# A change to a kernel

A Trainium2 kernel in raw Bass. Each change is traced through the code before it is run; then its result is given, and at the end why.

## The inputs

From the reference program:

~~~python
kernel_name = 'mk_adj_resnorm_d4_adj_r2_85d72c'
~~~

The reference program's inputs, by name, type and shape:

~~~text
x: float32 [8, 1024, 128]
adj: float32 [1024, 1024]
L0_gnn_g_w: float32 [257]
L0_gnn_g_b: float32 []
L0_gnn_weight: float32 [128, 128]
L0_gnn_bias: float32 [128]
L1_gnn_w: float32 [128, 128]
L1_gnn_a_src: float32 [128]
L1_gnn_a_dst: float32 [128]
L2_gnn_Theta1: float32 [640, 128]
L2_gnn_bias: float32 [128]
L3_gnn_weight_1: float32 [128, 128, 7]
~~~

## The kernel

This version passes the check below. Parts that the changes do not touch are left out, as marked.

~~~python
from contextlib import ExitStack
import concourse.bass as bass
from concourse import mybir
ALU = mybir.AluOpType
ACT = mybir.ActivationFunctionType
F32 = mybir.dt.float32
F32R = mybir.dt.float32r
BF16 = mybir.dt.bfloat16
P = 128
S = 2
EPS = 1e-5
SLOPE = 0.2
FAR = -1e30
def gnn_kernel(
# ... lines 15 to 20 left out
    b_rel: bass.AP,
# ... lines 22 to 24 left out
    theta: bass.AP,
# ... lines 26 to 28 left out
):
    B, N, D = x.shape
    NB = N // P
    PAIRS = B // S
    K_CHEB = theta.shape[0] // D
    K_CONV = w_conv.shape[2]
    assert D == P and w_att.shape == (D, D) and K_CHEB == 5 and K_CONV == 7 and NB == 8
    x_v = x.rearrange("(q s) (ib p) d -> q s p ib d", s=S, p=P)
    out_v = out.rearrange("(q s) (ib p) d -> q s p ib d", s=S, p=P)
    adj_v = adj.rearrange("(nb p) w -> nb p w", p=P)
    adj_c = adj.rearrange("(nb p) (wb c) -> wb p nb c", p=P, c=P)
    early = nc.dram_tensor("after_relation", (B, N, D), F32, kind="Internal").ap()
    early_v = early.rearrange("(q s) (ib p) d -> q s p ib d", s=S, p=P)
    mid = nc.dram_tensor("after_attention", (B, N, D), F32, kind="Internal").ap()
    mid_v = mid.rearrange("(q s) (ib p) d -> q s p ib d", s=S, p=P)
    dst_row = nc.dram_tensor("dst_row", (S, N), F32, kind="Internal").ap()
    shift_row = nc.dram_tensor("shift_row", (S, 2, N), F32, kind="Internal").ap()
    def wait(eng, sem, value):
        if not isinstance(value, int) or value > 0:
            eng.wait_ge(sem, value)
    ctx = ExitStack()
    with ctx:
        def sb(name, shape, dt=F32, c=ctx):
            return c.enter_context(nc.sbuf_tensor(name, shape, dt))
        def psum(name, shape, c=ctx):
            return c.enter_context(nc.psum_tensor(name, shape, F32))
        def sem(name, c=ctx):
            return c.enter_context(nc.semaphore(name))
        at_hi = sb("at_hi", [P, NB, N], F32R)
        at_lo = sb("at_lo", [P, NB, N], F32R)
        ident = sb("ident", [P, P])
        eps_t = sb("eps_t", [P, S * NB])
        half_t = sb("half_t", [P, S * NB])
# ... lines 62 to 69 stand in the diff
            w1 = sb("w1", [P, D + 2], F32, c12)
# ... lines 71 to 77 stand in the diff
                att_w_t = sb("att_w_t", [P, D], F32, c)
                a_sd = sb("a_sd", [P, 2], F32, c)
                tp = psum("tp", [P, 4, 512], c)
                tw = psum("tw", [P, 512], c)
                td = psum("td", [P, 512], c)
                adj_in = [sem(f"adj_in{n}", c) for n in range(NB)]
                w_in = sem("w_in", c)
                g_in = sem("g_in", c)
                att_in = sem("att_in", c)
                zeroed = sem("zeroed", c)
                made = sem("made", c)
                t_ready = sem("t_ready", c)
                hi_done = sem("hi_done", c)
                lo_done = sem("lo_done", c)
                wt_ready = sem("wt_ready", c)
                wt_done = sem("wt_done", c)
                wsd_ready = sem("wsd_ready", c)
                block = c.enter_context(nc.Block())
                @block.sync
                def _(sp):
                    for n in range(NB):
                        sp.dma_start(a_in[:, n, :], adj_v[n]).then_inc(adj_in[n], 16)
                    for s in range(S):
                        sp.dma_start(xin[:, :, s, :], x_v[0, s]).then_inc(x_in[s], 16)
                    sp.dma_start(w0[:, 0:D], w_rel).then_inc(w_in, 16)
                    col = g_w.rearrange("(n a) -> n a", a=1)
                    sp.dma_start(w0[:, D:D + 1], col[D:2 * D, :]).then_inc(w_in, 16)
# ... lines 105 to 121 stand in the diff
                @block.tensor
                def _(pe):
                    pe.wait_ge(made, 1)
                    pe.wait_ge(att_in, 64)
                    nc.tensor.transpose(tw[:, 0:P], w1[:, 0:D], ident[:]).then_inc(wt_ready, 1)
                    for h in range(2):
                        for jb in range(NB):
                            u = h * NB + jb
                            if u >= 4:
                                pe.wait_ge(lo_done, u - 3)
                            for k in range(4):
                                ib = h * 4 + k
                                if jb == 0:
                                    pe.wait_ge(adj_in[ib], 16)
                                last = nc.tensor.transpose(tp[:, u % 4, k * P:(k + 1) * P],
                                                           a_in[:, ib, jb * P:(jb + 1) * P], ident[:])
                            last.then_inc(t_ready, 1)
                    pe.wait_ge(wt_done, 1)
                    nc.tensor.matmul(td[:, 0:2], att_w_t[:], a_sd[:], start=True, stop=True).then_inc(wsd_ready, 1)
                @block.scalar
                def _(act):
                    act.dma_start(w1[:, 0:D], w_att).then_inc(att_in, 16)
# ... lines 144 to 147 left out
                    nc.scalar.activation(att_w_t[:], tw[:, 0:P], ACT.Copy).then_inc(wt_done, 1)
                    for u in range(2 * NB):
                        h, jb = u // NB, u % NB
                        act.wait_ge(t_ready, u + 1)
                        nc.scalar.activation(at_hi[:, jb, h * 512:(h + 1) * 512], tp[:, u % 4, :],
                                             ACT.Copy).then_inc(hi_done, 1)
                    act.wait_ge(wsd_ready, 1)
                    nc.scalar.activation(w1[:, D:D + 2], td[:, 0:2], ACT.Copy)
                @block.vector
                def _(dve):
                    def mask(n):
                        dve.wait_ge(adj_in[n], 16)
                        nc.vector.tensor_scalar(mask_n[:, n, :], a_in[:, n, :], 0.0, FAR, ALU.is_le, ALU.mult)
                    for n in range(NB // 2):
                        mask(n)
                    for u in range(2 * NB):
# ... lines 164 to 168 left out
                        nc.vector.tensor_tensor(at_lo[:, jb, half], tp[:, u % 4, :],
                                                at_hi[:, jb, half].bitcast(F32), ALU.subtract).then_inc(lo_done, 1)
            with ExitStack() as c:
# ... lines 172 to 181 left out
                row = sb("row", [P, S, D], F32, c)
# ... lines 183 to 198 left out
                e_sd = sb("e_sd", [P, S, NB, 2], F32, c)
                e_d2 = sb("e_d2", [P, S, NB], F32, c)
                e_d8 = sb("e_d8", [P, S, NB], F32, c)
# ... lines 202 to 210 left out
                RING = 5
# ... lines 212 to 216 left out
                U_T, U_V, U_S, U_Y, U_H = 0, 4, 10, 11, 19
# ... lines 218 to 229 left out
                stored = [sem(f"stored{s}", c) for s in range(S)]
                x1_in = [sem(f"x1_in{s}", c) for s in range(S)]
                dst_out = sem("dst_out", c)
                dst_in = sem("dst_in", c)
# ... lines 234 to 250 left out
                def _(sp):
                    def dst_to_row(p, s):
                        sp.wait_ge(freed["a"], p * REL["a"] + order[U_H + 5 * s + 4])
                        sp.dma_start(dst_row[s].rearrange("(ib p) -> p ib", p=P), e_sd[:, s, :, 1],
                                     allow_slow_non_contiguous=True).then_inc(dst_out, 16)
                    def spread_dst(p, s):
                        sp.wait_ge(dst_out, p * (16 * S) + (16 * s + 16))
                        sp.dma_start(dst_bc[:], dst_row[s].partition_broadcast(P)).then_inc(dst_in, 16)
# ... lines 259 to 263 left out
                    def spread_shift(p, s):
                        sp.wait_ge(shift_out, p * (32 * S) + (32 * s + 32))
                        for k in range(2):
                            sp.dma_start(shift_bc[:, s, k, :],
                                         shift_row[s, k].partition_broadcast(P)).then_inc(shift_in[s], 16)
                    def store(p, s):
                        sp.wait_ge(x2_ready[s], p + 1)
                        sp.dma_start(mid_v[p, s], x1[:, s, :, :]).then_inc(stored[s], 16)
# ... lines 272 to 276 left out
                    def residual(p, s):
                        wait(sp, stored[s], p * 16)
# ... lines 279 to 283 left out
                    def steady(p, more):
# ... lines 285 to 290 left out
                        spread_dst(p + 1, 0)
                        store(p, 0)
                        residual(p + 1, 0)
                        dst_to_row(p + 1, 1)
                        shift_to_row(p + 1, 0)
                        spread_dst(p + 1, 1)
                        spread_shift(p + 1, 0)
                        store(p, 1)
                        residual(p + 1, 1)
                    reload(1)
                    save(0)
                    for s in range(S):
                        residual(0, s)
                    dst_to_row(0, 0)
                    spread_dst(0, 0)
                    dst_to_row(0, 1)
                    shift_to_row(0, 0)
                    spread_dst(0, 1)
                    spread_shift(0, 0)
                    with sp.Fori(0, PAIRS - 2) as p:
                        steady(p, True)
# ... lines 312 to 317 stand in the diff
                        store(PAIRS - 1, s)
                    for s in range(S):
                        sp.wait_ge(stored[s], 16 * PAIRS)
                @block.tensor
                def _(pe):
                    def bank(p, u):
                        before = u - RING
                        if before < 0:
                            before = before + SLOTS
                            p = p - 1
                        if before == UNITS:
                            before -= RING
                        if not (isinstance(p, int) and p < 0):
                            wait(pe, freed[kinds[before]], p * REL[kinds[before]] + order[before])
                        return u % RING
                    def transposes(p, u, s, src):
                        for half in range(2):
                            if src is x0:
                                pe.wait_ge(x1_ready[s], p * 2 + (half + 1))
                            b = bank(p, u + half)
                            for k in range(4):
                                last = nc.tensor.transpose(ring[:, b, k * P:(k + 1) * P],
                                                           src[:, half * 4 + k, s, :], ident[:])
                            last.then_inc(unit_ready, 1)
                    def project(p, u, u_t, s, w):
                        wait(pe, freed["a"], p * REL["a"] + order[u_t + 1])
                        for g, (b0, n) in enumerate(GROUPS):
                            b = bank(p, u + g)
                            for k in range(n):
                                last = nc.tensor.matmul(v_view(b, n)[:, k, :], x_t[:, s, (b0 + k) * P:(b0 + k + 1) * P],
# ... lines 348 to 385 left out
                    def attend(p, s, b0, b1):
                        if b0 == 0:
                            pe.wait_ge(att_free, p * S + (s + 1))
                        for jb in range(b0, b1):
# ... lines 390 to 405 left out
                    with pe.Fori(0, PAIRS - 1) as p:
# ... lines 407 to 418 left out
                    for s in range(S):
                        attend(PAIRS - 1, s, 0, NB)
                @block.scalar
                def _(act):
                    def copy_t(p, u, s, total=False):
                        for half in range(2):
                            act.wait_ge(unit_ready, p * UNITS + (u + half + 1))
                            nc.scalar.activation(x_t[:, s, half * 512:(half + 1) * 512], ring[:, (u + half) % RING, :],
                                                 ACT.Copy,
                                                 accum_out=x_sum[:, s, half:half + 1] if total else None
                                                 ).then_inc(freed["a"], 1)
                    def relation(p):
                        for s in range(S):
                            copy_t(p, U_T + 2 * s, s, total=True)
                        for s in range(S):
                            for g, (b0, n) in enumerate(GROUPS):
                                u = U_V + 3 * s + g
                                act.wait_ge(unit_ready, p * UNITS + (u + 1))
                                src = v_view(u % RING, n)[:, :, 0:D]
                                nc.scalar.activation(v_f[:, b0:b0 + n, s, :], src, ACT.Copy)
                                nc.scalar.activation(v_hi[:, b0:b0 + n, s, :], src, ACT.Copy,
                                                     scale=w_r[:, 0:1]).then_inc(v_hi_done, 1)
                    def heads(p, s):
                        u = U_H + 5 * s
                        for g, (b0, n) in enumerate(GROUPS):
                            act.wait_ge(unit_ready, p * UNITS + (u + 2 + g + 1))
                            src = v_view((u + 2 + g) % RING, n)
                            nc.scalar.activation(h_ext[:, s, b0:b0 + n, 0:D], src[:, :, 0:D], ACT.Copy)
                            nc.scalar.activation(e_sd[:, s, b0:b0 + n, :], src[:, :, D:D + 2],
                                                 ACT.Copy).then_inc(freed["a"], 1)
# ... lines 449 to 461 left out
                    def expo(p, s, b0, b1):
                        for jb in range(b0, b1):
                            act.wait_ge(masked, p * (S * NB) + (s * NB + jb + 1))
                            nc.scalar.activation(pt[:, jb % TILES, :], pt[:, jb % TILES, :], ACT.Exp,
                                                 bias=e_d2[:, s, jb:jb + 1]).then_inc(exp_done, 1)
                    def steady(p, more):
                        expo(p, 0, 0, NB)
                        norm0(p + 1, 0)
                        copy_t(p + 1, U_H, 0)
                        expo(p, 1, 0, 1)
                        heads(p + 1, 0)
                        expo(p, 1, 1, 2)
                        norm0(p + 1, 1)
                        expo(p, 1, 2, 4)
                        norm1(p, 0)
                        copy_t(p + 1, U_H + 5, 1)
                        expo(p, 1, 4, NB)
                        heads(p + 1, 1)
                        if more:
                            relation(p + 2)
                        norm1(p, 1)
# ... lines 483 to 489 stand in the diff
                    with act.Fori(0, PAIRS - 2) as p:
                        steady(p, True)
                    steady(PAIRS - 2, False)
                    expo(PAIRS - 1, 0, 0, NB)
                    expo(PAIRS - 1, 1, 0, 4)
                    norm1(PAIRS - 1, 0)
                    expo(PAIRS - 1, 1, 4, NB)
                    norm1(PAIRS - 1, 1)
                @block.vector
                def _(dve):
                    count = [0]
                    def link(ins):
                        count[0] += 1
                        ins.then_inc(step, 1)
                        dve.wait_ge(step, count[0])
                    def restart():
                        dve.sem_clear(step)
                        count[0] = 0
                    def project(p):
                        for s in range(S):
                            for g, (b0, n) in enumerate(GROUPS):
                                u = U_V + 3 * s + g
                                src = v_view(u % RING, n)
                                dve.wait_ge(v_hi_done, p * (2 * 3) + (s * 3 + g + 1))
                                nc.vector.scalar_tensor_tensor(
                                    out=v_lo[:, b0:b0 + n, s, :], in0=src[:, :, 0:D], scalar=w_r[:, 0:1],
                                    in1=v_hi[:, b0:b0 + n, s, :].bitcast(F32), op0=ALU.mult, op1=ALU.subtract)
                                nc.vector.tensor_copy(s_j[:, b0:b0 + n, s, :], src[:, :, D + 1:D + 2]).then_inc(freed["d"], 1)
                    def sums(p):
                        dve.wait_ge(unit_ready, p * UNITS + (U_S + 1))
                        src = ring[:, U_S % RING, :].rearrange("p (k s d) -> p k s d", k=2, s=S)
# ... lines 521 to 527 stand in the diff
                    def row_sum(p, ib):
                        u = U_Y + ib
                        if ib == 0:
                            wait(dve, saved, p * (16 * S))
                        dve.wait_ge(unit_ready, p * UNITS + (u + 1))
                        nc.vector.tensor_tensor(x0[:, ib, :, :], ring[:, u % RING, 0:S * D].rearrange("p (s d) -> p s d", s=S),
                                                row[:], ALU.add).then_inc(freed["d"], 1)
                    def row_stats(p, ib):
                        dve.wait_ge(freed["d"], p * REL["d"] + order[U_Y + ib])
                        for s in range(S):
# ... lines 538 to 550 stand in the diff
                                                            in1=z_t[:, s, :], op0=ALU.mult, op1=ALU.max))
                        nc.vector.tensor_tensor(shift[:, s, 0, :], src, m_t[:, s, :], ALU.subtract)
                        nc.vector.scalar_tensor_tensor(out=shift[:, s, 1, :], in0=src, scalar=SLOPE, in1=m_t[:, s, :],
                                                       op0=ALU.mult, op1=ALU.subtract).then_inc(shift_ready, 1)
                    def leaky(p, s, jb):
                        if jb == 0:
                            dve.wait_ge(shift_in[s], p * 32 + 32)
                        dve.wait_ge(tile_free, p * (S * NB) + (s * NB + jb + 1))
                        nc.vector.scalar_tensor_tensor(out=pt[:, jb % TILES, :], in0=shift_bc[:, s, 0, :],
                                                       scalar=e_d8[:, s, jb:jb + 1], in1=shift_bc[:, s, 1, :],
                                                       op0=ALU.add, op1=ALU.max).then_inc(leaky_done, 1)
                    def mask(p, s, jb):
                        tile = pt[:, jb % TILES, :]
                        dve.wait_ge(leaky_done, p * (S * NB) + (s * NB + jb + 1))
                        nc.vector.tensor_tensor(tile, tile, mask_t[:, jb, :], ALU.add).then_inc(masked, 1)
                    def scores(p, s, b0, b1):
                        for jb in range(b0, b1 + 1):
                            if jb < b1:
                                leaky(p, s, jb)
                            if jb > b0:
                                mask(p, s, jb - 1)
                    def finish(p, s):
                        dve.wait_ge(tile_free, p * (S * NB) + (s * NB + NB + TILES))
                        dve.wait_ge(x1_in[s], p * 16 + 16)
                        for g, (b0, n) in enumerate(GROUPS):
                            src = att[:, g, 0:n * (D + 1)].rearrange("p (k c) -> p k c", c=D + 1)
                            last = nc.vector.reciprocal(r_den[:, b0:b0 + n], src[:, :, D])
                        link(last)
                        for g, (b0, n) in enumerate(GROUPS):
                            for k in range(n):
                                last = nc.vector.scalar_tensor_tensor(
                                    out=x1[:, s, b0 + k, :], in0=att[:, g, k * (D + 1):k * (D + 1) + D],
                                    scalar=r_den[:, b0 + k:b0 + k + 1], in1=x1[:, s, b0 + k, :], op0=ALU.mult, op1=ALU.add)
                        last.then_inc(att_free, 1)
                        dve.wait_ge(att_free, p * S + (s + 2))
                        for ib in range(NB):
                            last = nc.vector.bn_stats(stats1[:, ib, :], x1[:, s, ib, :])
                        last.then_inc(stats1_ready, 1)
                    project(0)
                    sums(0)
                    for ib in range(NB):
                        row_sum(0, ib)
                        row_stats(0, ib)
                    for jb in range(NB):
                        nc.vector.tensor_scalar(mask_t[:, jb, :], at_hi[:, jb, :].bitcast(F32), 0.0, FAR,
                                                ALU.is_le, ALU.mult)
                    maximum(0, 0)
                    project(1)
                    restart()
                    def steady(p, more):
                        scores(p, 0, 0, 2)
                        sums(p + 1)
                        maximum(p, 1)
                        for n in range(NB // 2):
                            leaky(p, 0, n + 2)
                            row_sum(p + 1, 2 * n)
                            mask(p, 0, n + 2)
                            row_stats(p + 1, 2 * n)
                            if n == NB // 2 - 1:
                                scores(p, 0, 6, 7)
                            row_sum(p + 1, 2 * n + 1)
                            row_stats(p + 1, 2 * n + 1)
                        scores(p, 0, 7, NB)
                        scores(p, 1, 0, 2)
                        finish(p, 0)
                        scores(p, 1, 2, NB)
                        maximum(p + 1, 0)
                        if more:
                            project(p + 2)
                        finish(p, 1)
                        restart()
                    with dve.Fori(0, PAIRS - 2) as p:
                        steady(p, True)
                    steady(PAIRS - 2, False)
                    scores(PAIRS - 1, 0, 0, 2)
                    maximum(PAIRS - 1, 1)
                    scores(PAIRS - 1, 0, 2, NB)
                    scores(PAIRS - 1, 1, 0, 2)
                    finish(PAIRS - 1, 0)
                    scores(PAIRS - 1, 1, 2, NB)
                    finish(PAIRS - 1, 1)
                @block.gpsimd
                def _(pool):
                    def link(ins):
                        ins.then_inc(pool_step, 1)
                        pool.wait_ge(pool_step, 1)
                        pool.sem_clear(pool_step)
                    def root(st, rs, nm, done):
                        tt = pool.tensor_tensor
                        tt(apart[:], st[:, :, 1], st[:, :, 4], ALU.subtract)
                        tt(within[:], st[:, :, 2], st[:, :, 5], ALU.add)
                        link(tt(means[:], st[:, :, 1], st[:, :, 4], ALU.add))
                        tt(within_e[:], within[:], four[:, 1, :], ALU.add)
                        link(tt(apart2[:], apart[:], apart[:], ALU.mult))
                        link(tt(between[:], apart2[:], four[:, 0, :], ALU.mult))
                        link(tt(dev[:], within_e[:], between[:], ALU.add))
                        link(tt(root_dev[:], dev[:], half_t[:, 0:NB], ALU.pow))
                        tt(rs, root_dev[:], four[:, 2, :], ALU.mult)
                        link(tt(m_rs[:], means[:], root_dev[:], ALU.mult))
                        tt(nm, m_rs[:], four[:, 3, :], ALU.mult).then_inc(done, 1)
# ... lines 651 to 653 left out
                            root(stats[:, s, :, :], rs0[:, s, :], nm0[:, s, :], nm0_ready)
                    def finish(p, s):
                        pool.wait_ge(stats1_ready, p * S + (s + 1))
                        root(stats1[:], rs1[:], nm1[:], nm1_ready)
                    for n, value in enumerate((D / 4, D * EPS, D ** 0.5, -D ** 0.5 / 2)):
                        last = pool.memset(four[:, n, :], value)
                    link(last)
                    relation(0)
                    with pool.Fori(0, PAIRS - 1) as p:
                        relation(p + 1)
                        for s in range(S):
                            finish(p, s)
                    for s in range(S):
                        finish(PAIRS - 1, s)
        with ExitStack() as c:
            a_hi = sb("a_hi", [P, NB, N], F32R, c)
            a_lo = sb("a_lo", [P, NB, N], F32R, c)
            STAGE = 3
            a_in = sb("a_part", [P, STAGE, NB, P], F32, c)
            xb = sb("xb", [P, NB, S, D], F32, c)
            x_t = sb("x_t3", [P, NB, S, D], F32, c)
# ... lines 675 to 681 stand in the diff
            stats = sb("stats3", [P, 2, S, 6], F32, c)
            mv = sb("mv3", [P, 2, S, 2], F32, c)
            var_e = sb("var_e3", [P, 2, S], F32, c)
            rs = sb("rs3", [P, 2, S], F32, c)
            RING = 8
            ring = psum("ring3", [P, RING, 512], c)
            HOPS = (2, 3)
            kinds, base = [], []
            for hops in HOPS:
                base.append(len(kinds))
                kinds += ["a"] * (NB // 2) + ["d"] * (NB * (1 + hops))
            UNITS = len(kinds)
            assert UNITS % RING == 0
            REL = {k: kinds.count(k) for k in "ad"}
            order = [kinds[:u + 1].count(kinds[u]) for u in range(UNITS)]
            SPLITS = NB * sum(HOPS)
# ... lines 698 to 704 stand in the diff
            bias_in = sem("bias_in", c)
            copied = sem("copied", c)
            unit_ready = sem("unit_ready3", c)
            freed = {"a": sem("freed_by_scalar3", c), "d": sem("freed_by_vector3", c)}
            split_hi = sem("split_hi", c)
            mv_ready = sem("mv_ready3", c)
            rs_ready = sem("rs_ready3", c)
            normed = sem("normed", c)
            stored = sem("stored3", c)
            step = sem("step3", c)
            pool_step = sem("pool_step3", c)
            block = c.enter_context(nc.Block())
            BLOCKS = len(HOPS) * NB
            @block.sync
            def _(sp):
# ... lines 720 to 729 stand in the diff
                    if n >= STAGE:
                        sp.wait_ge(a_lo_done, n - STAGE + 1)
                    sp.dma_start(a_in[:, n % STAGE, :, :], adj_c[n]).then_inc(adj_in[n % STAGE], 16)
                with sp.Fori(0, PAIRS - 1) as q:
# ... lines 734 to 741 stand in the diff
                    before = u - RING
                    if before < 0:
                        before, q = before + UNITS, q - 1
                    if not (isinstance(q, int) and q < 0):
                        wait(pe, freed[kinds[before]], q * REL[kinds[before]] + order[before])
                    return u % RING
                def times_w(q, b, ib, w, start):
                    for s in range(S):
                        last = nc.tensor.matmul(ring[:, b, s * D:(s + 1) * D], x_t[:, ib, s, :], w,
                                                start=start, stop=(start or s == S - 1))
                    return last
                def layer(q, n, src, a_h, a_l, w):
                    u = base[n]
                    def transposes(t):
                        if n == 0 and t == 0:
                            pe.wait_ge(mid_in, q * (16 * S) + 16 * S)
                        if n == 1:
                            pe.wait_ge(normed, q * BLOCKS + (2 * t + 2))
                        b = bank(q, u + t)
                        for k in range(2):
                            for s in range(S):
                                last = nc.tensor.transpose(ring[:, b, (k * S + s) * P:(k * S + s + 1) * P],
                                                           src[:, 2 * t + k, s, :], ident[:])
# ... lines 765 to 768 left out
                    if isinstance(q, int) and q == 0:
                        pe.wait_ge((w2_ready, w3_ready)[n], 1)
# ... lines 771 to 773 left out
                        b = bank(q, u + ib)
                        times_w(q, b, ib, w[:, 0, :], True).then_inc(unit_ready, 1)
                    for hop in range(HOPS[n]):
                        u += NB
                        for ib in range(NB):
                            if isinstance(q, int) and q == 0 and n == 0 and hop == 0:
                                pe.wait_ge(a_lo_done, ib + 1)
                            b = bank(q, u + ib)
                            for jb in range(NB):
                                if ib == 0:
                                    wait(pe, freed["d"], q * REL["d"] + order[u - NB + jb])
                                for k, (a, z) in enumerate(((a_h, z_hi), (a_h, z_lo), (a_l, z_hi))):
                                    nc.tensor.matmul(ring[:, b, 0:S * D], a[:, jb, ib * P:(ib + 1) * P],
                                                     z[:, hop % 2, jb, :, :].rearrange("p s d -> p (s d)"),
                                                     start=(jb == 0 and k == 0), stop=False)
                            times_w(q, b, ib, w[:, hop + 1, :], False).then_inc(unit_ready, 1)
                def pair(q):
                    layer(q, 0, xin, a_hi, a_lo, w2)
                    layer(q, 1, xb, at_hi, at_lo, w3)
                pair(0)
                with pe.Fori(1, PAIRS) as q:
# ... lines 795 to 800 stand in the diff
                        act.wait_ge(unit_ready, q * UNITS + (u + t + 1))
                        nc.scalar.activation(x_t[:, 2 * t:2 * t + 2, :, :].rearrange("p k s d -> p (k s d)"),
# ... lines 803 to 827 stand in the diff
                    pair(q)
            @block.vector
            def _(dve):
                count = [0]
                def link(ins):
                    count[0] += 1
                    ins.then_inc(step, 1)
                    dve.wait_ge(step, count[0])
                def weights():
                    dve.wait_ge(theta_in, 16)
                    th = w_all[:, 0:K_CHEB * D].rearrange("p (k o) -> p k o", o=D)
                    nc.vector.tensor_tensor(w2[:, 1, :], th[:, 1, :], th[:, 3, :], ALU.add)
                    link(nc.vector.tensor_tensor(w2[:, 0, :], th[:, 2, :], th[:, 4, :], ALU.add))
                    link(nc.vector.tensor_tensor(w2[:, 2, :], th[:, 0, :], w2[:, 0, :], ALU.subtract))
                    nc.vector.tensor_scalar(w2[:, 0, :], w2[:, 0, :], 2.0, None, ALU.mult).then_inc(w2_ready, 1)
                    dve.wait_ge(conv_in, 16)
                    cv = w_all[:].rearrange("p (o k) -> p k o", k=K_CONV)
                    nc.vector.tensor_copy(w3[:, 3, :], cv[:, 0, :])
                    for k in range(3):
                        last = nc.vector.tensor_tensor(w3[:, 2 - k, :], cv[:, 1 + k, :], cv[:, 4 + k, :], ALU.add)
                    last.then_inc(w3_ready, 1)
                def stats_of(ib):
                    for s in range(S):
                        last = nc.vector.bn_stats(stats[:, ib % 2, s, :], xb[:, ib, s, :])
                    link(last)
                    for s in range(S):
                        last = nc.vector.bn_aggr(mv[:, ib % 2, s, :], stats[:, ib % 2, s, :])
                    last.then_inc(mv_ready, 1)
                def norm(q, n, ib):
                    dve.wait_ge(rs_ready, q * BLOCKS + (n * NB + ib + 1))
                    for s in range(S):
# ... lines 859 to 881 stand in the diff
                        dve.wait_ge(unit_ready, q * UNITS + (u + ib + 1))
                        got = ring[:, (u + ib) % RING, 0:S * D].rearrange("p (s d) -> p s d", s=S)
                        if n == 0:
                            nc.vector.tensor_tensor(y_t[:], got, bias2[:], ALU.add).then_inc(freed["d"], 1)
                            dve.wait_ge(freed["d"], q * REL["d"] + order[u + ib])
                            link(nc.vector.scalar_tensor_tensor(out=xb[:, ib, :, :].rearrange("p s d -> p (s d)"),
                                                                in0=y_t[:].rearrange("p s d -> p (s d)"), scalar=0.0,
                                                                in1=xb[:, ib, :, :].rearrange("p s d -> p (s d)"),
                                                                op0=ALU.max, op1=ALU.add))
                        else:
                            nc.vector.tensor_tensor(xb[:, ib, :, :], got, xb[:, ib, :, :], ALU.add).then_inc(freed["d"], 1)
                            dve.wait_ge(freed["d"], q * REL["d"] + order[u + ib])
                        stats_of(ib)
                        if ib > 0:
                            norm(q, n, ib - 1)
                    norm(q, n, NB - 1)
                def pair(q):
                    layer(q, 0)
                    layer(q, 1)
                    dve.sem_clear(step)
                    count[0] = 0
# ... lines 903 to 905 left out
                with dve.Fori(1, PAIRS) as q:
                    pair(q)
            @block.gpsimd
            def _(pool):
                def roots(q):
                    for n in range(BLOCKS):
                        k = n % 2
                        pool.wait_ge(mv_ready, q * BLOCKS + (n + 1))
                        pool.tensor_tensor(var_e[:, k, :], mv[:, k, :, 1], eps_t[:, 0:S], ALU.add).then_inc(pool_step, 1)
# ... lines 915 to 917 left out
                with pool.Fori(0, PAIRS) as q:
# ... lines 919 to 940 left out
~~~

## The check

Each version is built for the chip and then run in the instruction-level simulator with its race detector on. The run must end, and the outputs must be finite and agree with the reference within bounds. A version can fail by a data race, a semaphore race, a deadlock, NaN or inf, wrong values, a read of memory that it has not written, or a refusal by the build. The simulator fills memory that was never written with NaN and refuses most reads of bytes that still belong to an earlier tile.

## Change 1, to the kernel above

~~~diff
--- before.py
+++ after.py
@@ -62,8 +62,9 @@
         xin = sb("xin", [P, NB, S, D])
         x_in = [sem(f"x_in{s}") for s in range(S)]
         mid_in = sem("mid_in")
+        w_all = sb("w_all", [P, K_CONV * D])
+        theta_in = sem("theta_in")
         with ExitStack() as c12:
-            ones = sb("ones", [P, P], F32, c12)
             mask_n = sb("mask_n", [P, NB, N], BF16, c12)
             mask_t = sb("mask_t", [P, NB, N], BF16, c12)
             w0 = sb("w0", [P, D + 2], F32, c12)
@@ -71,7 +72,7 @@
             w_r = sb("w_r", [P, 1], F32, c12)
             gb = sb("gb", [P, 1], F32, c12)
             g_i = sb("g_i", [P, 1], F32, c12)
-            bias0 = sb("bias0", [P, S, D], F32, c12)
+            bias0 = sb("bias0", [P, D], F32, c12)
             h_ext = sb("h_ext", [P, S, NB, D + 1], F32, c12)
             with ExitStack() as c:
                 a_in = sb("a_in", [P, NB, N], F32, c)
@@ -105,17 +106,15 @@
                     sp.dma_start(w0[:, D + 1:D + 2], col[0:D, :]).then_inc(w_in, 16)
                     sp.dma_start(w_r[:], g_w[2 * D:2 * D + 1].partition_broadcast(P)).then_inc(w_in, 16)
                     sp.dma_start(gb[:], g_b.rearrange("(a b) -> a b", a=1)[0].partition_broadcast(P)).then_inc(w_in, 16)
-                    for s in range(S):
-                        sp.dma_start(bias0[:, s, :], b_rel.partition_broadcast(P)).then_inc(w_in, 16)
+                    sp.dma_start(bias0[:], b_rel.partition_broadcast(P)).then_inc(w_in, 16)
                     sp.dma_start(g_i[:], col[D:2 * D, :]).then_inc(w_in, 16)
-                    sp.wait_ge(w_in, 16 * (6 + S))
+                    sp.wait_ge(w_in, 16 * 7)
                 @block.gpsimd
                 def _(pool):
                     pool.memset(ident[:], 0.0).then_inc(zeroed, 1)
                     pool.wait_ge(zeroed, 1)
                     pool.affine_select(out=ident[:], in_=ident[:], compare_op=ALU.not_equal, fill=1.0,
                                        base=0, pattern=[[-1, P]], channel_multiplier=1).then_inc(made, 1)
-                    pool.memset(ones[:], 1.0)
                     pool.memset(eps_t[:], EPS)
                     pool.memset(half_t[:], -0.5)
                     pool.memset(h_ext[:, :, :, D:D + 1], 1.0)
@@ -312,6 +311,8 @@
                     steady(PAIRS - 2, False)
                     shift_to_row(PAIRS - 1, 1)
                     spread_shift(PAIRS - 1, 1)
+                    sp.dma_start(w_all[:, 0:K_CHEB * D].rearrange("p (k o) -> p k o", o=D),
+                                 theta.rearrange("(k f) o -> f k o", f=D)).then_inc(theta_in, 16)
                     for s in range(S):
                         sp.dma_start(xin[:, :, s, :], mid_v[0, s]).then_inc(mid_in, 16)
                     for s in range(S):
@@ -483,7 +484,6 @@
                     relation(0)
                     for s in range(S):
                         norm0(0, s)
-                    for s in range(S):
                         copy_t(0, U_H + 5 * s, s)
                         heads(0, s)
                     relation(1)
@@ -521,7 +521,8 @@
                         for t in range(S):
                             nc.vector.scalar_tensor_tensor(out=mix[:, t, :], in0=src[:, 0, t, :], scalar=g_i[:, 0:1],
                                                            in1=ident[:], op0=ALU.mult, op1=ALU.add)
-                        link(nc.vector.tensor_tensor(row[:], src[:, 1, :, :], bias0[:], ALU.add))
+                        link(nc.vector.tensor_tensor(row[:], src[:, 1, :, :],
+                                                     bias0[:].unsqueeze(1).broadcast_to([P, S, D]), ALU.add))
                         nc.vector.scalar_tensor_tensor(out=row[:], in0=src[:, 0, :, :], scalar=gb[:, 0:1],
                                                        in1=row[:], op0=ALU.mult, op1=ALU.add).then_inc(freed["d"], 1)
                         dve.wait_ge(freed["d"], p * REL["d"] + order[U_S])
@@ -538,13 +539,16 @@
                             last = nc.vector.bn_stats(stats[:, s, ib, :], x0[:, ib, s, :])
                         if ib == NB - 1:
                             last.then_inc(stats0_ready, 1)
-                    def maximum(p, s):
-                        dve.wait_ge(dst_in, p * (16 * S) + (16 * s + 16))
-                        nc.vector.tensor_scalar(e_d2[:, s, :], e_sd[:, s, :, 1], SLOPE, None, ALU.mult)
-                        nc.vector.tensor_scalar(e_d8[:, s, :], e_sd[:, s, :, 1], 1.0 - SLOPE, None, ALU.mult)
-                        for ib in range(NB):
+                    def maximum(p, s, b0=0, b1=NB):
+                        if b0 == 0:
+                            dve.wait_ge(dst_in, p * (16 * S) + (16 * s + 16))
+                            nc.vector.tensor_scalar(e_d2[:, s, :], e_sd[:, s, :, 1], SLOPE, None, ALU.mult)
+                            nc.vector.tensor_scalar(e_d8[:, s, :], e_sd[:, s, :, 1], 1.0 - SLOPE, None, ALU.mult)
+                        for ib in range(b0, b1):
                             link(nc.vector.tensor_tensor_reduce(junk[:], mask_n[:, ib, :], dst_bc[:], 1.0,
                                                                 3 * FAR, ALU.add, ALU.max, top[:, s, ib:ib + 1]))
+                        if b1 < NB:
+                            return
                         src = e_sd[:, s, :, 0]
                         link(nc.vector.tensor_tensor(z_t[:, s, :], src, top[:, s, :], ALU.add))
                         link(nc.vector.scalar_tensor_tensor(out=m_t[:, s, :], in0=z_t[:, s, :], scalar=SLOPE,
@@ -675,7 +679,6 @@
             z_hi = sb("z_hi", [P, 2, NB, S, D], F32R, c)
             z_lo = sb("z_lo", [P, 2, NB, S, D], F32R, c)
             y_t = sb("y_t3", [P, S, D], F32, c)
-            w_all = sb("w_all", [P, K_CONV * D], F32, c)
             w2 = sb("w2", [P, 3, D], F32, c)
             w3 = sb("w3", [P, 4, D], F32, c)
             bias2 = sb("bias2", [P, S, D], F32, c)
@@ -698,7 +701,6 @@
             adj_in = [sem(f"adj_part{n}", c) for n in range(STAGE)]
             a_hi_done = sem("a_hi_done", c)
             a_lo_done = sem("a_lo_done", c)
-            theta_in = sem("theta_in", c)
             conv_in = sem("conv_in", c)
             w2_ready = sem("w2_ready", c)
             w3_ready = sem("w3_ready", c)
@@ -720,10 +722,10 @@
                 def load_x(q):
                     for s in range(S):
                         sp.dma_start(xin[:, :, s, :], mid_v[q, s]).then_inc(mid_in, 16)
-                def store(q):
-                    sp.wait_ge(normed, q * BLOCKS + BLOCKS)
-                    for s in range(S):
-                        sp.dma_start(out_v[q, s], xb[:, :, s, :]).then_inc(stored, 16)
+                def store(q, b0=0, b1=NB):
+                    sp.wait_ge(normed, q * BLOCKS + (BLOCKS - NB + b1))
+                    for s in range(S):
+                        sp.dma_start(out_v[q, s][:, b0:b1, :], xb[:, b0:b1, s, :]).then_inc(stored, 16)
                 for s in range(S):
                     sp.dma_start(bias2[:, s, :], b_cheb.partition_broadcast(P)).then_inc(bias_in, 16)
                 for n in range(NB):
@@ -734,8 +736,9 @@
                     sp.wait_ge(copied, q + 1)
                     load_x(q + 1)
                     store(q)
-                store(PAIRS - 1)
-                sp.wait_ge(stored, 16 * S * PAIRS)
+                store(PAIRS - 1, 0, NB - 2)
+                store(PAIRS - 1, NB - 2, NB)
+                sp.wait_ge(stored, 16 * S * (PAIRS + 1))
             @block.tensor
             def _(pe):
                 def bank(q, u):
@@ -795,6 +798,10 @@
                     pair(q)
             @block.scalar
             def _(act):
+                def split_graph(i):
+                    act.wait_ge(adj_in[i % STAGE], 16 * (i // STAGE + 1))
+                    nc.scalar.activation(a_hi[:, :, i * P:(i + 1) * P], a_in[:, i % STAGE, :, :],
+                                         ACT.Copy).then_inc(a_hi_done, 1)
                 def layer(q, n):
                     u = base[n]
                     for t in range(NB // 2):
@@ -803,25 +810,23 @@
                                              ring[:, (u + t) % RING, :], ACT.Copy).then_inc(freed["a"], 1)
                     u += NB // 2
                     for k in range(HOPS[n]):
+                        opening = isinstance(q, int) and q == 0 and n == 0 and k == 0
                         for ib in range(NB):
+                            if opening and ib == NB // 2:
+                                split_graph(0)
                             act.wait_ge(unit_ready, q * UNITS + (u + ib + 1))
                             nc.scalar.activation(z_hi[:, k % 2, ib, :, :].rearrange("p s d -> p (s d)"),
                                                  ring[:, (u + ib) % RING, 0:S * D], ACT.Copy).then_inc(split_hi, 1)
                         u += NB
-                        if isinstance(q, int) and q == 0 and n == 0 and k == 0:
-                            for i in range(NB):
-                                act.wait_ge(adj_in[i % STAGE], 16 * (i // STAGE + 1))
-                                nc.scalar.activation(a_hi[:, :, i * P:(i + 1) * P], a_in[:, i % STAGE, :, :],
-                                                     ACT.Copy).then_inc(a_hi_done, 1)
+                        if opening:
+                            for i in range(1, NB):
+                                split_graph(i)
                         if n == 0 and k == 0:
                             wait(act, stored, q * (16 * S))
                             nc.scalar.activation(xb[:], xin[:], ACT.Copy).then_inc(copied, 1)
                 def pair(q):
                     layer(q, 0)
                     layer(q, 1)
-                act.dma_start(w_all[:, 0:K_CHEB * D].rearrange("p (k o) -> p k o", o=D),
-                              theta.rearrange("(k f) o -> f k o", f=D)).then_inc(theta_in, 16)
-                act.wait_ge(w2_ready, 1)
                 act.dma_start(w_all[:], w_conv.rearrange("i o k -> i (o k)")).then_inc(conv_in, 16)
                 pair(0)
                 with act.Fori(1, PAIRS) as q:
@@ -859,23 +864,28 @@
                         last = nc.vector.tensor_scalar(xb[:, ib, s, :], xb[:, ib, s, :], mv[:, ib % 2, s, 0:1],
                                                        rs[:, ib % 2, s:s + 1], ALU.subtract, ALU.mult)
                     last.then_inc(normed, 1)
+                def split_graph(i):
+                    dve.wait_ge(a_hi_done, i + 1)
+                    nc.vector.tensor_tensor(a_lo[:, :, i * P:(i + 1) * P], a_in[:, i % STAGE, :, :],
+                                            a_hi[:, :, i * P:(i + 1) * P].bitcast(F32),
+                                            ALU.subtract).then_inc(a_lo_done, 1)
                 def layer(q, n):
                     u = base[n] + NB // 2
                     done = NB * sum(HOPS[:n])
                     for k in range(HOPS[n]):
+                        opening = isinstance(q, int) and q == 0 and n == 0 and k == 0
                         for ib in range(NB):
+                            if opening and ib == NB // 2:
+                                split_graph(0)
                             dve.wait_ge(split_hi, q * SPLITS + (done + k * NB + ib + 1))
                             nc.vector.tensor_tensor(z_lo[:, k % 2, ib, :, :].rearrange("p s d -> p (s d)"),
                                                     ring[:, (u + ib) % RING, 0:S * D],
                                                     z_hi[:, k % 2, ib, :, :].rearrange("p s d -> p (s d)").bitcast(F32),
                                                     ALU.subtract).then_inc(freed["d"], 1)
                         u += NB
-                        if isinstance(q, int) and q == 0 and n == 0 and k == 0:
-                            for i in range(NB):
-                                dve.wait_ge(a_hi_done, i + 1)
-                                nc.vector.tensor_tensor(a_lo[:, :, i * P:(i + 1) * P], a_in[:, i % STAGE, :, :],
-                                                        a_hi[:, :, i * P:(i + 1) * P].bitcast(F32),
-                                                        ALU.subtract).then_inc(a_lo_done, 1)
+                        if opening:
+                            for i in range(1, NB):
+                                split_graph(i)
                     for ib in range(NB):
                         if n == 0 and ib == 0:
                             dve.wait_ge(copied, q + 1)
~~~

### Trace

1. The hunks, in order:
   - `w_all` (7*128 fp32, 3584 bytes per partition) and `theta_in` move to the outer `ctx`; `ones` goes; `bias0` shrinks from [P, S, D] to [P, D].
   - The `b_rel` load becomes one DMA and the wait becomes `16 * 7`; the memset of `ones` goes.
   - Phase 2 sync gains the theta DMA into `w_all[:, 0:640]`.
   - Scalar's prologue merges two loops over `s`.
   - `sums` reads `bias0` through a broadcast.
   - `maximum` gains `b0`, `b1`.
   - Phase 3 drops its own `w_all` and `theta_in`.
   - `store` gains block bounds, the last store is split, and the final count rises.
   - Scalar and Vector both get `split_graph`, with index 0 placed before `ib == 4`.
   - Scalar loses its theta DMA and also `act.wait_ge(w2_ready, 1)`.

2. The `w_in` count. The increments are `w_rel`, the two columns of `w0`, `w_r`, `gb`, `bias0` and `g_i`. That is seven, or 112, and the wait is `16 * 7` = 112. It closes.

3. `ones`. The printed lines hold no other reader, though many lines of phase 2 are left out, so a use there cannot be seen. The row sums now come from `accum_out=x_sum`. Nothing printed fails.

4. Is the broadcast `bias0` operand legal? `bias0[:].unsqueeze(1).broadcast_to([P, S, D])` is 128 partitions with a stride-0 step of count 2 and then 128 elements. Dim 0 still steps one row. The other input `src[:, 1, :, :]` is in PSUM, so only one tensor comes from PSUM, which the Trainium skill's PSUM page allows. The bytes are written by the phase 1 DMA, and sync waits for it before that block ends. It closes.

5. `maximum(p, s, b0=0, b1=NB)`. Every printed call passes two arguments. So `b0 == 0` is true, the loop runs 0..7, and `b1 < NB` is false. The instructions are unchanged.

6. The merged Scalar prologue. The order is now `norm0(0,0)`, `copy_t(0,19,0)`, `heads(0,0)`, `norm0(0,1)`, `copy_t(0,24,1)`, `heads(0,1)`. Could Tensor need `norm0(0,1)` before it gives units 19 to 23? `transposes` waits on `x1_ready[s]` per `s`, and for s=0 that comes from the first item. The Tensor prologue order stands in lines left out (390 to 405). If Tensor takes s=0 units before s=1 units, as the unit numbers run, there is no cycle. No fault is shown.

7. The last stores. `store(PAIRS-1, 0, 6)` waits on `normed` at q*16 + (16 - 8 + 6) = q*16 + 14. Layer 1 norms block `ib` as increment 8 + ib + 1, so 14 means blocks 0..5 are done, exactly the range stored. The second waits for q*16 + 16 and stores blocks 6 and 7. `stored` gets S DMAs for each of PAIRS-1 loop trips, then 2*S, so S*(PAIRS+1)*16. The final wait equals that. Scalar's `wait(act, stored, q * (16 * S))` has its largest q at PAIRS-1, where the PAIRS-1 earlier full stores give the value and no split store has begun, because the split store needs later norms. It closes.

8. `split_graph`. Could moving index 0 make a cycle? Scalar does `z_hi` for ib = 0..3, then waits `adj_in[0]` at 16, then writes `a_hi` columns 0..127 and raises `a_hi_done` to 1. Vector does four `z_lo`, then waits `a_hi_done` at 1. Sync issues loads 0, 1, 2 with no wait, since `n >= STAGE` is false, so `adj_in[0]` arrives. Load 3 waits `a_lo_done` at 1, which Vector gives after split 0; load 7 waits for 5. Tensor reaches units 8 to 11 of hop 0 once `freed` rises, and its bank u-8 was freed by the `a` and `d` counters that do not depend on later splits. Splits 1..7 follow after ib=7. Each count is used in order, so no deadlock.

9. The theta load. It is issued on sync near the end of phase 2, into `w_all`, which no phase 2 engine uses in the printed lines. Vector waits `dve.wait_ge(theta_in, 16)` in `weights()`, a full 16, so the read follows the landing of theta.

10. The w_conv load. Scalar's phase 3 program now has, after the function definitions:
    `act.dma_start(w_all[:], w_conv.rearrange("i o k -> i (o k)")).then_inc(conv_in, 16)`
    and then `pair(0)`. It writes all 896 columns of `w_all`, including the 640 that hold theta. Before, `act.wait_ge(w2_ready, 1)` stood in front of it. Which line now holds this write back until Vector has read theta? Vector's readers are the three `tensor_tensor` on `th[:, 1..4, :]` and `th[:, 0, :]`, and `w2_ready` is raised only on the `tensor_scalar` after them. `weights()` lives in the phase 3 Vector program, since `w2` is allocated there, so a phase boundary cannot put these reads earlier. Its calling line is among those left out, but no place in that block precedes Scalar's first instruction by a semaphore, because Scalar waits on nothing before the DMA.

11. Could something else order it? The only wait on `conv_in` is Vector's own, after `w2_ready`, which orders the conv read, not the conv write. `theta_in` is waited on by Vector only, so Scalar has no wait on `theta_in` between the theta DMA's write and the w_conv DMA's write into the same bytes. Sync's final wait in phase 2 is on `stored[s]`, which says nothing about Vector's reads of theta. The Trainium skill's DMA page says two DMAs through the same engine are not ordered and that the completion semaphore is the ordering an author has. So the overwrite and Vector's reads of `w_all[:, 0:640]` are concurrent accesses with no order. That is a fault whatever the timing, since a race detector looks at ordering.

12. Space. Phases 1 and 2 gain 3584 - 512 - 512 = 2560 bytes; phase 3's demand is the same. The total cannot be formed from the printed lines, so it is not weighed.

13. Weighing. The unordered overwrite of theta in `w_all` is present on every schedule. If not stopped, it would give wrong `w2` on some timings, but the unordered access is met first. No deadlock or count fault was found. The forecast is a data race on `w_all` between Scalar's w_conv DMA and Vector's theta reads.

Verdict before the run: it fails with a data race (chance of passing: 3 in 100).

### Result

The version failed with a data race.

~~~text
RaceCondition: Single-core race (core 0)
READ(w_all) without proper synchronization with prior op WRITE(w_all) that updates conv_in to 16, but this READ only waited on conv_in >= 0. The prior op is SDMA packets on HWDGE queue of Activation (qActDynamicHW) engines 0,1,2,3,4,5,6,7,8,9,10,11,12,13,14,15 (#4 on engine 0).
Prior Instruction I-5711 : ACT DMACopy out=[dt.float32@w_all_set:[[896, 128], [1, 896]]] in=[dt.float32@in_L3_gnn_weight_1_dram_set:[[896, 128], [1, 896]]] queue=qActDynamicHW mode=Copy oob_is_err=True cce_op=AluOpType.bypass single_packet=False ant_dge_precooked=True  update:S[conv_in]+=16
Current Instruction I-6033 : DVE TensorTensor wait:S[theta_in]>=16 out=[dt.float32@w2_set+128:[[384, 128], [1, 128]]] in=[dt.float32@w_all_set+128:[[896, 128], [1, 128]], dt.float32@w_all_set+384:[[896, 128], [1, 128]]] op=AluOpType.add 
~~~

## Trying a fix

Step 10 found it. I-5711 is Scalar's w_conv load, raising `conv_in` by 16; I-6033 is Vector's `th[:, 1, :]` plus `th[:, 3, :]` (offsets 128, 384), having waited only on `theta_in`. Restoring Scalar's deleted `w2_ready` wait directly before that load orders it after every theta read.

~~~diff
--- before.py
+++ after.py
@@ -828,4 +828,5 @@
                     layer(q, 0)
                     layer(q, 1)
+                act.wait_ge(w2_ready, 1)
                 act.dma_start(w_all[:], w_conv.rearrange("i o k -> i (o k)")).then_inc(conv_in, 16)
                 pair(0)
~~~

`w2_ready` rises on the last `w2` write, after Vector's `theta_in` wait and its theta reads, so both theta accesses precede the overwrite. `weights()` needs nothing from Scalar before that increment, and theta now comes from sync in phase 2, so no cycle appears. No count or space changes. The remaining risk is a second fault hidden by the first, in `split_graph` or the split store; their counts close on recount. Chance of passing: 92 in 100.

The patched version passed the check.

The run confirms that the restored wait clears the race and that the rest of change 1 passes with it; the patched version was not run on a chip. The patch cures the fault. It gives up one deletion of the change: the w_conv load, and `pair(0)` behind it, wait for `w2_ready` again. The forecast's no-cycle claim partly rests on the left-out call of `weights()`.

## Why change 1 failed

A DMA that overwrites bytes which another engine reads must be ordered after the last of those reads; inside one block, as here, that takes a semaphore path. The message shows that the read and the overwrite are unordered, and the code shows that the read must come first. The message names the write as the prior operation, but a wait on `conv_in` before the theta read would only make Vector read w_conv data. Before the change, `act.wait_ge(w2_ready, 1)` was the path.

On a chip, Vector could read w_conv data as theta and build a wrong `w2` (not run). No wait holds the w_conv DMA back until Vector has read theta, so the harm is real.

The trace in hindsight. Step 10 decided it. Step 8 is false in a detail. It says the banks for units 8 to 11 were "freed by the `a` and `d` counters"; u-8 gives units 0 to 3, all kind "a", so only `freed["a"]` counts there. Its "units 8 to 11 of hop 0" fits the `k == 0` loops of Scalar and Vector; in Tensor's own loop, hop 0 starts at unit 12. Its no-cycle finding is unaffected.

Steps 3, 6 and 10 leaned partly on left-out lines: uses of `ones`, Tensor's prologue order, and the call of `weights()`. The patched version keeps the removal of `ones` and the merged Scalar loop and passes, which settles the first two doubts for this check; the message settles the third. Step 11's second pair, theta write against w_conv write, is ordered in the patched version, since `w2_ready` follows the wait on `theta_in`.

To carry over. When a change deletes a wait, check whether it guarded a later write into a buffer that is still being read, and find what else orders that write after the last reader.
